# A change to a kernel

A Trainium2 kernel in raw Bass. Each change is traced through the code before it is run; then its result is given, and at the end why.

## The inputs

The reference program's inputs, by name, type and shape:

~~~text
L0_attn_hidden_states: float32 [1, 2048, 512]
L0_attn_w_qkv: float32 [1536, 512]
L0_attn_b_qkv: float32 [1536]
L0_ffn_gate_w: float32 [16, 512]
L0_ffn_sgate_w: float32 [1, 512]
L0_ffn_w13: float32 [16, 704, 512]
L0_ffn_w2: float32 [16, 512, 352]
L0_ffn_shared_gate_up_w: float32 [2816, 512]
L0_ffn_shared_down_w: float32 [512, 1408]
L0_c: float32 [1, 512]
L0_wmod: float32 [512, 3072]
~~~

## The kernel

This version passes the check below. Parts that the changes do not touch are left out, as marked.

~~~python
import numpy as np
import concourse.bass as bass
from concourse import mybir
from concourse.alu_op_type import AluOpType as ALU
from contextlib import ExitStack
F32 = mybir.dt.float32
F32R = mybir.dt.float32r
BF16 = mybir.dt.bfloat16
I32 = mybir.dt.int32
U32 = mybir.dt.uint32
ACT = mybir.ActivationFunctionType
X = mybir.AxisListType.X
P = 128
TOKENS = 2048
DIM = 512
HEADS = 16
HEAD = DIM // HEADS
KC = DIM // P
TT = TOKENS // P
EXPERTS = 16
TOP = 4
# ... lines 22 to 24 left out
MASKED = -1e30
def staged(eng, n, stages, period=2, peeled=0):
    leads = [lead for _, lead in stages]
    start, end = peeled - min(leads), n - max(leads)
    end -= (end - start) % period
    def step(s):
        for stage, lead in stages:
            if 0 <= s + lead < n:
                stage(s + lead, (s + lead) % period)
    for s in range(-max(leads), start):
        step(s)
    with eng.Fori(0, (end - start) // period) as i:
        for u in range(period):
            for stage, lead in stages:
                stage(period * i + (start + u + lead), (start + u + lead) % period)
    for s in range(end, n - min(leads)):
        step(s)
def settle(eng, settled):
    eng.sem_inc(settled, 1)
def tile_of(ap, t):
    if isinstance(t, int):
        return ap[:, t]
    return ap[:, bass.ds(t, 1)].squeeze(1)
def rows_of(dram, t, rows=P):
    return dram[bass.ds(t * rows, rows), :]
def norm_and_project(nc, persist, x, w_qkv_t, b_qkv, rope, c, w_mod_t):
    ctx = ExitStack()
    with ctx:
        def sb(name, shape, dt=F32):
            return ctx.enter_context(nc.sbuf_tensor(name, shape, dt))
        def sem(name):
            return ctx.enter_context(nc.semaphore(name))
# ... lines 57 to 62 left out
        c_rows = sb("c_rows", [P, KC, P])
        x_sb = sb("x_sb", [P, 2, DIM])
# ... lines 65 to 71 left out
        qk_cos = sb("qk_cos", [P, 2, 2 * DIM])
        qk_sin = sb("qk_sin", [P, 2 * DIM])
# ... lines 74 to 79 stand in the diff
        R, V = persist.R, persist.V
        sgn, mag = qk_sin[:, 0:DIM], qk_sin[:, DIM:2 * DIM]
# ... lines 82 to 84 left out
        w_mod = [flat_R[:, j * KC * DIM:(j + 1) * KC * DIM] for j in range(4)]
# ... lines 86 to 90 left out
        x_loaded = [sem(f"x_loaded{i}") for i in range(2)]
# ... lines 92 to 94 left out
        mod_ready = sem("mod_ready")
        w_hi_ready = sem("w_hi_ready")
        w_lo_ready = sem("w_lo_ready")
# ... lines 98 to 109 left out
        vec_step = sem("vec_step")
# ... lines 111 to 116 stand in the diff
        ident_ready = sem("ident_ready")
        block = ctx.enter_context(nc.Block())
        @block.sync
        def _(sync):
            sync.dma_start(cvec[:, 0, :], c).then_inc(c_loaded, 16)
            def load_mod(j):
                sync.dma_start(w_mod[j], w_mod_t[:, j].rearrange("p k n -> p (k n)")).then_inc(wmod_loaded[j], 16)
# ... lines 124 to 136 stand in the diff
            load_x(2, 0)
# ... lines 138 to 145 left out
        def _(pool):
            nc.gpsimd.memset(ident[:], 0.0).then_inc(ident_step, 1)
# ... lines 148 to 153 stand in the diff
                pool.wait_ge(xn_ready, t + 1)
                nc.gpsimd.tensor_tensor(h[:, u], h[:, u], mod[1], ALU.mult).then_inc(h_scaled, 1)
# ... lines 156 to 166 left out
        def _(act):
            act.wait_ge(c_loaded, 16)
# ... lines 169 to 190 stand in the diff
            nc.vector.tensor_scalar(cvec[:, 2], cvec[:, 1], 1.0, None, ALU.add).then_inc(vec_step, 1)
# ... lines 192 to 260 left out
        @block.tensor
        def _(pe):
# ... lines 263 to 284 stand in the diff
                    for k in range(KC):
                        ks = slice(k * P, (k + 1) * P)
                        ns = slice(n * DIM, (n + 1) * DIM)
                        for m, (a, b) in enumerate(((hT_lo, w_hi), (hT_hi, w_lo), (hT_hi, w_hi))):
# ... lines 289 to 322 stand in the diff
        if n in late:
            events.append(("O", late[n]))
        if n:
            events.append(("A", blocks[n - 1]))
# ... lines 327 to 360 stand in the diff
    with ctx:
        def sb(name, shape, dt=F32):
            return ctx.enter_context(nc.sbuf_tensor(name, shape, dt))
        def psum(name, shape):
            return ctx.enter_context(nc.psum_tensor(name, shape, F32))
# ... lines 366 to 392 stand in the diff
        x_taken = sem("x_taken")
# ... lines 394 to 399 left out
        p_used = sem("p_used")
# ... lines 401 to 462 stand in the diff
            def handle(eng, kind, q, u, e, ahead):
                if kind == "T":
# ... lines 465 to 468 left out
                elif kind == "S":
# ... lines 470 to 472 left out
                    nc.scalar.activation(probs[b][:, :, e["skip"]:], ps_s[b][:, :, e["skip"]:], ACT.Exp,
                                         scale=HEAD ** -0.5).then_inc(p_ready, 1)
# ... lines 475 to 492 stand in the diff
                    eng.wait_ge(m_ready, m + 1)
# ... lines 494 to 500 stand in the diff
                    eng.wait_ge(max_step, head * 2 + 1)
                    nc.vector.tensor_scalar(neg_max[:, 0], row_max[:], -1.0, None, ALU.mult).then_inc(max_step, 1)
# ... lines 503 to 512 stand in the diff
                    o = ps_x[:, 0:SLICE * 2 * (HEAD + 1)].rearrange("p (j h f) -> p j h f", h=2, f=HEAD + 1)
                    nc.vector.reciprocal(o_inv[:], o[:, :, :, HEAD:]).then_inc(inv_ready, 1)
# ... lines 515 to 519 left out
        @block.tensor
        def _(pe):
# ... lines 522 to 529 stand in the diff
                if kind == "T":
                    if e["g"] == 0 and e["kind"] == 0:
# ... lines 532 to 550 stand in the diff
                    eng.wait_ge(neg_ready, q * 2 + (e["hh"] + 1))
                    nc.tensor.transpose(ps_x[0:32, 0:P], neg_max[:].rearrange("p a t -> p (a t)").bitcast(F32),
                                        ident[:]).then_inc(x_ready, 1)
# ... lines 554 to 559 stand in the diff
                    qs = slice(e["s"] * DIM + skip, (e["s"] + 1) * DIM)
                    diagonal = e["kt"] >= SLICE * e["s"]
                    for hh in range(2):
# ... lines 563 to 569 stand in the diff
                    b, n, skip = e["b"] % 2, q * BLOCKS + e["b"], e["skip"]
                    eng.wait_ge(p_ready, n + (1 + CREDITS))
# ... lines 572 to 591 left out
def norm_and_route(nc, persist, x, gates_t):
    ctx = ExitStack()
    with ctx:
        def sb(name, shape, dt=F32):
            return ctx.enter_context(nc.sbuf_tensor(name, shape, dt))
        def sem(name):
            return ctx.enter_context(nc.semaphore(name))
        R, ident = persist.R, persist.ident
        h2T_hi, h2T_lo = persist.wide_hi, persist.wide_lo
        mod = sb("mod2", [P, 3, DIM])
# ... lines 602 to 605 left out
        x1 = sb("x1", [P, 2, DIM])
# ... lines 607 to 622 left out
        picked = sb("picked", [P, TT, TOP, EXPERTS])
# ... lines 624 to 632 left out
        slot_number = sb("slot_number", [P, TT, TOP])
# ... lines 634 to 637 left out
        tile_iota = sb("tile_iota", [P, SLOT_TILES, 1])
# ... lines 639 to 647 stand in the diff
        ps_g = ctx.enter_context(nc.psum_tensor("ps_g", [P, TT, LOGITS], F32))
# ... lines 649 to 651 left out
        x_loaded = [sem(f"x_in_loaded{i}") for i in range(2)]
# ... lines 653 to 671 left out
        exps_ready = sem("exps_ready")
# ... lines 673 to 684 stand in the diff
            sync.dma_start(mod[:], persist.mod_dram[:, 0:3]).then_inc(consts_loaded, 16)
# ... lines 686 to 701 left out
        def _(pool):
# ... lines 703 to 706 left out
            nc.gpsimd.iota(expert_iota[:], [[1, EXPERTS]], base=0, channel_multiplier=0,
                           allow_small_or_imprecise_dtypes=True).then_inc(const_ready, 1)
            nc.gpsimd.iota(full_iota[:], [[SLOTS, MOST]], base=0, channel_multiplier=0,
# ... lines 710 to 716 stand in the diff
            nc.gpsimd.affine_select(out=earlier_tok[:], in_=earlier_tok[:], compare_op=ALU.is_gt, fill=0.0, base=0,
                                    pattern=[[1, P]], channel_multiplier=-1).then_inc(const_ready, 1)
# ... lines 719 to 721 left out
            def modulate(t, u):
                pool.wait_ge(xn_ready, t + 1)
                nc.gpsimd.tensor_tensor(h2[:, u], h2[:, u], mod[:, 2], ALU.mult).then_inc(h2_scaled, 1)
                pool.wait_ge(h2_scaled, t + 1)
# ... lines 726 to 747 stand in the diff
            nc.scalar.activation(gate_hi[:], gate_raw[:], ACT.Copy).then_inc(gate_hi_ready, 1)
            def std(t, u):
# ... lines 750 to 767 left out
        def _(vec):
# ... lines 769 to 799 left out
            def then(instruction):
                steps[0] += 1
                instruction.then_inc(route_step, 1)
                vec.wait_ge(route_step, steps[0])
# ... lines 804 to 835 left out
            then(nc.vector.tensor_tensor(end_tile[:, 0], first_tile[:], n_tiles[:, 0], ALU.add))
            then(nc.vector.tensor_scalar(first_slot[:, 0], first_tile[:], float(SLOTS), None, ALU.mult))
# ... lines 838 to 844 stand in the diff
            then(nc.vector.tensor_scalar(tile_number[:], tile_number[:], float(EXPERTS - 1), None, ALU.min))
            then(nc.vector.tensor_copy(persist.tile_expert[:], tile_number[:]))
# ... lines 847 to 878 left out
CHUNKS = SHARED // P
SPANS = TOKENS // DIM
def shared_expert(nc, persist, w_shared_t):
    GU = KC * 2 * P
    ctx = ExitStack()
    with ctx:
        def sb(name, shape, dt=F32):
            return ctx.enter_context(nc.sbuf_tensor(name, shape, dt))
        def sem(name):
            return ctx.enter_context(nc.semaphore(name))
        h2T_hi, h2T_lo, total = persist.wide_hi, persist.wide_lo, persist.shared_sum
# ... lines 890 to 894 left out
        a_hi = [sb(f"sh_a_hi{i}", [P, DIM], F32R) for i in range(2)]
# ... lines 896 to 901 stand in the diff
        zeroed = sem("sh_zeroed")
# ... lines 903 to 909 left out
        block = ctx.enter_context(nc.Block())
        N = CHUNKS * SPANS
# ... lines 912 to 915 left out
        def _(sync):
            for j in range(2):
                sync.dma_start(raw[j][:], w_shared_t[j]).then_inc(loaded[j], 16)
            def load(j, u):
                sync.wait_ge(w_hi_ready, j - 1)
                sync.wait_ge(w_lo_ready, j - 1)
                sync.dma_start(raw[u][:], w_shared_t[bass.ds(j, 1)].rearrange("o p n -> p (o n)")).then_inc(loaded[u], 16)
            with sync.Fori(0, (CHUNKS - 2) // 2) as i:
# ... lines 924 to 929 stand in the diff
                act.wait_ge(loaded[u], 16 * (j // 2 + 1) if isinstance(j, int) else (j - u) * 8 + 16)
# ... lines 931 to 1001 left out
        def sb(name, shape, dt=F32):
            return ctx.enter_context(nc.sbuf_tensor(name, shape, dt))
        def sem(name):
            return ctx.enter_context(nc.semaphore(name))
        ident = persist.ident
# ... lines 1007 to 1025 left out
        ps_x = ctx.enter_context(nc.psum_tensor("ex_ps_x", [P, KC, SLOTS], F32))
# ... lines 1027 to 1050 left out
        block = ctx.enter_context(nc.Block())
        N = SLOT_TILES
        def arrivals(t, u, each=16):
# ... lines 1054 to 1075 left out
        def _(pool):
            pool.wait_ge(table_ready, 1)
            def gather(t, u):
                if not (isinstance(t, int) and t < 2):
                    pool.wait_ge(x_turned, t - 1)
                nc.gpsimd.tensor_copy(now[u][:], slot_tok[:, 2 * t:2 * t + 2] if isinstance(t, int) else
                                      slot_tok[:, bass.ds(2 * t, 2)]).then_inc(now_ready, 1)
                pool.wait_ge(now_ready, t + 1)
                settle(pool, persist.settled)
                for c in range(2):
                    pool.indirect_dma_start(rows[u][:, c], None, persist.h2_dram,
                                            bass.IndirectOffsetOnAxis(ap=now[u][:, c:c + 1], axis=0)
                                            ).then_inc(gathered[u], 16)
            staged(pool, N, [(gather, 2)], peeled=2)
# ... lines 1090 to 1190 left out
def combine(nc, persist, out):
    ctx = ExitStack()
    with ctx:
        def sb(name, shape, dt=F32):
# ... lines 1195 to 1236 stand in the diff
                for j in range(TOP):
                    pool.indirect_dma_start(picked[u][:, j], None, persist.y_dram,
# ... lines 1239 to 1268 stand in the diff
    def kept(name, shape, dt=F32):
        return nc.dram_tensor(name, shape, dt, kind="Internal").ap()
    persist = Kept()
    persist.mod_dram = kept("mod_dram", [P, 4, DIM])
    persist.x1_dram = kept("x1_dram", [TOKENS, DIM])
    persist.h2_dram = kept("h2_dram", [TOKENS, DIM])
    persist.slot_token = kept("slot_token", [SLOT_TILES * SLOTS, 1], I32)
    persist.y_dram = kept("y_dram", [SLOT_TILES * SLOTS, DIM])
    with ExitStack() as whole:
        persist.settled = whole.enter_context(nc.semaphore("settled"))
        def sb(stack, name, shape, dt=F32):
            return stack.enter_context(nc.sbuf_tensor(name, shape, dt))
# ... lines 1281 to 1288 stand in the diff
            persist.R = sb(attending, "R", [P, TT, 2 * DIM])
# ... lines 1290 to 1294 left out
        persist.shared_sum = sb(whole, "shared_sum", [P, TT, DIM])
# ... lines 1296 to 1341 left out
~~~

## The check

Each version is built for the chip and then run in the instruction-level simulator with its race detector on. The run must end, and the outputs must be finite and agree with the reference within bounds. A version can fail by a data race, a semaphore race, a deadlock, NaN or inf, wrong values, a read of memory that it has not written, or a refusal by the build. The simulator fills memory that was never written with NaN and refuses most reads of bytes that still belong to an earlier tile.

## Change 1, to the kernel above

~~~diff
--- before.py
+++ after.py
@@ -74,6 +74,7 @@
         ps_t = [ctx.enter_context(nc.psum_tensor(f"ps_t{i}", [P, DIM], F32)) for i in range(2)]
         ps_qkv = [ctx.enter_context(nc.psum_tensor(f"ps_qkv{i}", [P, E3], F32)) for i in range(2)]
         first_mod = sb("first_mod", [P, 2, DIM])
+        ps_mod = [ps_qkv[j // 3][:, (j % 3) * DIM:(j % 3 + 1) * DIM] for j in range(6)]
         later = qk[:].rearrange("p u (j n) -> p (u j) n", n=DIM)
         mod = [first_mod[:, 0], first_mod[:, 1], later[:, 0], later[:, 1], later[:, 2], later[:, 3]]
         ident = persist.ident
@@ -111,6 +112,7 @@
         pool_step = sem("pool_step")
         h_scaled = sem("h_scaled")
         ident_step = sem("ident_step")
+        const_step = sem("const_step")
         gate_step = sem("gate_step")
         gates_ready = sem("gates_ready")
         mod_kept = sem("mod_kept")
@@ -124,13 +126,15 @@
             load_mod(0)
             load_mod(1)
             sync.dma_start(x_sb[:, 0], x[0:P, :]).then_inc(x_loaded[0], 16)
+            sync.dma_start(x_sb[:, 1], x[P:2 * P, :]).then_inc(x_loaded[1], 16)
+            load_mod(2)
+            load_mod(3)
             for k in range(KC):
                 sync.dma_start(w_raw[k], w_qkv_t[:, k]).then_inc(w_loaded[k], 16)
             sync.dma_start(bias[:], b_qkv.partition_broadcast(P)).then_inc(tables_loaded, 16)
             sync.dma_start(rope_sb[:], rope).then_inc(tables_loaded, 16)
-            for j in range(2, 6):
-                load_mod(j)
-            sync.dma_start(x_sb[:, 1], x[P:2 * P, :]).then_inc(x_loaded[1], 16)
+            load_mod(4)
+            load_mod(5)
             def load_x(t, u):
                 sync.wait_ge(xn_ready, t - 1)
                 sync.dma_start(x_sb[:, u], rows_of(x, t)).then_inc(x_loaded[u], 16)
@@ -148,6 +152,20 @@
             pool.wait_ge(ident_step, 1)
             nc.gpsimd.affine_select(out=ident[:], in_=ident[:], compare_op=ALU.not_equal, fill=1.0, base=0,
                                     pattern=[[-1, P]], channel_multiplier=1).then_inc(ident_ready, 1)
+            ident_bf, mask, own_tile = persist.ident_bf, persist.mask, persist.own_tile
+            nc.gpsimd.memset(ident_bf[:], 0.0).then_inc(const_step, 1)
+            nc.gpsimd.memset(mask[:], 0.0).then_inc(const_step, 1)
+            nc.gpsimd.memset(own_tile[:], 0.0).then_inc(const_step, 1)
+            pool.wait_ge(const_step, 3)
+            nc.gpsimd.affine_select(out=ident_bf[:], in_=ident_bf[:], compare_op=ALU.not_equal, fill=1.0, base=0,
+                                    pattern=[[-1, P]], channel_multiplier=1)
+            nc.gpsimd.affine_select(out=mask[:], in_=mask[:], compare_op=ALU.is_ge, fill=MASKED, base=0,
+                                    pattern=[[-1, P]], channel_multiplier=1)
+            for part in range(2):
+                nc.gpsimd.affine_select(out=own_tile[:], in_=own_tile[:], compare_op=ALU.not_equal, fill=1.0,
+                                        base=-TT * part, pattern=[[-1, TT]],
+                                        channel_multiplier=1).then_inc(const_step, 1)
+                pool.wait_ge(const_step, 4 + part)
             pool.wait_ge(mod_ready, 2)
             pool.wait_ge(tables_loaded, 32)
             def modulate(t, u):
@@ -169,22 +187,23 @@
             nc.scalar.activation(cvec[:, 1], cvec[:, 0], ACT.Exp, scale=-1.0).then_inc(c_exp, 1)
             def evacuate_mod(j):
                 act.wait_ge(mod_summed, j + 1)
-                nc.scalar.activation(mod[j], ps_t[j % 2][:], ACT.Copy,
+                nc.scalar.activation(mod[j], ps_mod[j], ACT.Copy,
                                      bias=1.0 if j in (1, 4) else 0.0).then_inc(mod_ready, 1)
             for k in range(KC):
                 if k < 2:
                     evacuate_mod(k)
                 act.wait_ge(w_loaded[k], 16)
                 nc.scalar.activation(w_hi[:, k], w_raw[k], ACT.Copy).then_inc(w_hi_ready, 1)
-            for j in range(2, 6):
-                evacuate_mod(j)
             def std(t, u):
                 act.wait_ge(var_ready, t + 1)
                 nc.scalar.activation(small[:, 1:2], small[:, 0:1], ACT.Sqrt).then_inc(std_ready, 1)
             def split_hi(t, u):
                 act.wait_ge(hT_summed, t + 1)
                 nc.scalar.activation(hT_hi[:, u], ps_t[u][:], ACT.Copy).then_inc(hT_hi_ready, 1)
-            staged(act, TT, [(std, 2), (split_hi, 1)])
+                if isinstance(t, int) and t == 0:
+                    for j in range(2, 6):
+                        evacuate_mod(j)
+            staged(act, TT, [(std, 2), (split_hi, 1)], peeled=1)
         @block.vector
         def _(vec):
             vec.wait_ge(c_exp, 1)
@@ -263,22 +282,25 @@
             pe.wait_ge(c_ready, 1)
             def modulation(j):
                 pe.wait_ge(wmod_loaded[j], 16)
-                if j >= 2:
-                    pe.wait_ge(mod_ready, j - 1)
                 for k in range(KC):
-                    last = nc.tensor.matmul(ps_t[j % 2][:], c_rows[:, k], w_mod[j][:, k * DIM:(k + 1) * DIM],
+                    last = nc.tensor.matmul(ps_mod[j], c_rows[:, k], w_mod[j][:, k * DIM:(k + 1) * DIM],
                                             start=k == 0, stop=k == KC - 1)
                 last.then_inc(mod_summed, 1)
-            for j in range(6):
+            for j in range(4):
                 modulation(j)
             pe.wait_ge(ident_ready, 1)
-            pe.wait_ge(mod_ready, 6)
             def transpose_h(t, u):
                 pe.wait_ge(h_ready, t + 1)
                 for k in range(KC):
                     last = nc.tensor.transpose(ps_t[u][:, k * P:(k + 1) * P], h[:, u, k * P:(k + 1) * P], ident[:])
                 last.then_inc(hT_summed, 1)
+                if isinstance(t, int) and t == 0:
+                    modulation(4)
+                    modulation(5)
             def project(t, u):
+                if isinstance(t, int) and t == 0:
+                    pe.wait_ge(mod_ready, 6)
+                    pe.wait_ge(w_lo_ready, KC)
                 pe.wait_ge(hT_lo_ready, t + 1)
                 pe.wait_ge(qkv_read, t + 1)
                 for n in range(3):
@@ -289,34 +311,44 @@
                             last = nc.tensor.matmul(ps_qkv[u][:, ns], a[:, u, ks], b[:, k, ns],
                                                     start=k == 0 and m == 0, stop=k == KC - 1 and m == 2)
                 last.then_inc(qkv_summed, 1)
-            pe.wait_ge(w_lo_ready, KC)
             pe.sem_inc(qkv_read, 2)
-            staged(pe, TT, [(transpose_h, 1), (project, 0)])
+            staged(pe, TT, [(transpose_h, 1), (project, 0)], peeled=1)
 PAIRS = HEADS // 2
+AHEAD = 1.06
+BEHIND_SLICE = 1.5
 SLICE = 4
 STACK = 3 * HEAD
 def prepare_events():
-    events, m = [], 0
-    for hh in range(2):
-        for g in range(TT // SLICE):
-            for kind in range(2):
-                events.append(("T", dict(hh=hh, kind=kind, g=g)))
-            for qt in range(SLICE * g, SLICE * g + SLICE):
-                end = (qt + 1) * P
-                for n, start in enumerate(range(0, end, DIM)):
-                    stop = min(start + DIM, end)
-                    wide = start if stop - start >= 2 * P or start == 0 else start - P
-                    events.append(("M", dict(hh=hh, qt=qt, n=n, start=start, stop=stop, wide=wide, m=m)))
-                    m += 1
-        events.append(("N", dict(hh=hh, seen=m)))
-    return events, m
-def attend_events():
+    GROUPS = TT // SLICE
+    groups = [(hh, g) for hh in range(2) for g in range(GROUPS)]
+    turn = [[("T", dict(hh=hh, kind=kind, g=g)) for kind in range(2)] for hh, g in groups] + [[]]
+    events, m = list(turn[0]), 0
+    for (hh, g), coming in zip(groups, turn[1:]):
+        scores = []
+        for qt in range(SLICE * g, SLICE * g + SLICE):
+            end = (qt + 1) * P
+            for n, start in enumerate(range(0, end, DIM)):
+                stop = min(start + DIM, end)
+                wide = start if stop - start >= 2 * P or start == 0 else start - P
+                scores.append(("M", dict(hh=hh, g=g, qt=qt, n=n, start=start, stop=stop, wide=wide, m=m)))
+                m += 1
+        if hh == 1 and g == 0:
+            places = ((4, coming[1]), (2, ("N", dict(hh=0))), (1, coming[0]))
+        else:
+            places = tuple(zip((len(scores) // 2 + 1, 1), reversed(coming)))
+        for place, event in places:
+            scores.insert(place, event)
+        events += scores
+        if g == GROUPS - 1:
+            events.append(("R", dict(hh=hh, seen=m)))
+    return events + [("N", dict(hh=1))], m
+def attend_events(first=False, last=False):
     events, b, blocks = [], 0, []
     for s in range(TT // SLICE):
         for kt in range(SLICE * (s + 1)):
             blocks.append(dict(b=b, s=s, kt=kt, skip=max(0, kt - SLICE * s) * P, last=kt == SLICE * (s + 1) - 1))
             b += 1
-    late = {}
+    late = {} if first else {2: dict(s=TT // SLICE - 1, carried=True)}
     for n in range(len(blocks) + 1):
         if n < len(blocks):
             events.append(("S", blocks[n]))
@@ -327,34 +359,39 @@
             if blocks[n - 1]["last"]:
                 events.append(("E", dict(s=blocks[n - 1]["s"], blocks=n)))
                 late[n + 2] = dict(s=blocks[n - 1]["s"])
-    events += [("O", e) for n, e in late.items() if n > len(blocks)]
+    if last:
+        events += [("O", e) for n, e in late.items() if n > len(blocks)]
     return events, b
 def merged(prepare, attend):
-    cost = {"T": 0.25, "M": 1.0, "N": 0.5}
-    total = sum(cost[k] for k, _ in prepare)
-    work = [1 - e["skip"] / DIM / 2 for k, e in attend if k == "S"]
-    out, left, spent, done, n = [], list(prepare), 0.0, 0.0, 0
+    def cost(kind, e):
+        return max(e["stop"] - e["wide"], P) / DIM + 0.1 if kind == "M" else {"T": 0.4, "N": 0.4, "R": 1.2}[kind]
+    def share(kind, e):
+        return {"S": 0.35, "A": 0.65}.get(kind, 0.0) * (1 - e["skip"] / DIM / 2) if kind in "SA" else 0.0
+    total, work = sum(cost(k, e) for k, e in prepare), sum(share(k, e) for k, e in attend)
+    out, left, spent, done = [], list(prepare), 0.0, 0.0
     for kind, e in attend:
         out.append((kind, e))
-        if kind == "S":
-            done += work[n] / sum(work)
-            n += 1
-            while left and spent < total * min(1.0, done * 1.03):
-                spent += cost[left[0][0]]
-                out.append(left.pop(0))
+        done += share(kind, e) / work
+        more = BEHIND_SLICE if kind == "E" else 0.0
+        while left and spent < total * min(1.0, done * AHEAD) + more:
+            spent += cost(*left[0])
+            out.append(left.pop(0))
     return out + left
 def numbered(events):
-    out, use = [], 0
+    out, use, turned = [], 0, {}
     for kind, e in events:
-        out.append((kind, dict(e, use=use)))
+        out.append((kind, dict(e, use=use, turned=turned.get((e["hh"], e["g"])) if kind == "M" else 0)))
         use += kind in "TNO"
+        if kind == "T":
+            turned[e["hh"], e["g"]] = use
     return out, use
 def attention(nc, persist):
     prepare, M_UNITS = prepare_events()
-    attend, BLOCKS = attend_events()
-    both, STEP_USES = numbered(merged(prepare, attend))
+    first, BLOCKS = attend_events(first=True)
+    first, _ = numbered(merged(prepare, first))
+    both, STEP_USES = numbered(merged(prepare, attend_events()[0]))
+    last, _ = numbered(attend_events(last=True)[0])
     prepare, FIRST_USES = numbered(prepare)
-    attend, _ = numbered(attend)
     SLICES = TT // SLICE
     CREDITS = 2
     ctx = ExitStack()
@@ -366,27 +403,23 @@
         def sem(name):
             return ctx.enter_context(nc.semaphore(name))
         R, V, ident = persist.R, persist.V, persist.ident
+        ident_bf, mask, own_tile = persist.ident_bf, persist.mask, persist.own_tile
         qT = [[persist.wide_hi[:, 2 * i + j] for j in range(2)] for i in range(2)]
         kT = [[persist.wide_lo[:, 2 * i + j] for j in range(2)] for i in range(2)]
-        stack = [sb("k_stack", [P, TT, STACK], F32R), sb("q_stack", [P, TT, STACK], F32R)]
+        stack = [[sb(f"{name}_stack{hh}", [P, TT, STACK], F32R) for name in "kq"] for hh in range(2)]
         v_pair = [sb(f"v_pair{i}", [P, TT, 2, HEAD + 1]) for i in range(2)]
         probs = [sb(f"probs{i}", [P, 2, DIM]) for i in range(2)]
         part_max = sb("part_max", [P, TT, SLICE])
         row_max = sb("row_max", [P, TT])
         neg_max = sb("neg_max", [P, 2, TT], F32R)
-        own_tile = sb("own_tile", [32, TT, P], BF16)
-        ident_bf = sb("ident_bf", [P, P], BF16)
-        mask_qk = sb("mask_qk", [P, P], BF16)
-        mask_kq = sb("mask_kq", [P, P], BF16)
         o_sb = sb("o_sb", [HEAD + 1, 2, DIM])
         o_inv = sb("o_inv", [P, SLICE, 2, 1])
         ps_s = [psum(f"ps_s{i}", [P, 2, DIM]) for i in range(2)]
         ps_m = [psum(f"ps_m{i}", [P, DIM]) for i in range(2)]
         ps_o = psum("ps_o", [P, DIM])
         ps_x = psum("ps_x", [P, DIM])
-        const_step = sem("const_step")
-        const_ready = sem("const_ready")
         rows_set = sem("rows_set")
+        part_set = sem("part_set")
         stack_ready = sem("stack_ready")
         v_ready = sem("v_ready")
         x_ready = sem("x_ready")
@@ -401,62 +434,54 @@
         o_taken = sem("o_taken")
         inv_ready = sem("inv_ready")
         block = ctx.enter_context(nc.Block())
+        BUILD = 6
+        def build(eng, q, hh):
+            done = (q * 2 + hh) * BUILD
+            for kind, (parts, low) in enumerate((((0, 1), 2), ((0, 2), 1))):
+                col = (1 - kind) * DIM + q * (2 * HEAD) + hh * HEAD
+                src = R[:, :, bass.ds(col, HEAD)]
+                dst = [stack[hh][kind][:, :, n * HEAD:(n + 1) * HEAD] for n in range(3)]
+                for n in parts:
+                    eng.tensor_copy(dst[n], src).then_inc(stack_ready, 1)
+                eng.wait_ge(stack_ready, done + 3 * kind + 2)
+                settle(eng, persist.settled)
+                eng.tensor_tensor(dst[low], src, dst[0].bitcast(F32), ALU.subtract).then_inc(stack_ready, 1)
         def walk(handle):
             def run(eng):
                 def step(p, u, events):
                     for kind, e in events:
-                        ahead = FIRST_USES + p * STEP_USES + e["use"]
-                        if kind in "TMN":
+                        ahead = FIRST_USES + e["use"] if events is first else p * STEP_USES + (FIRST_USES - 1 + e["use"])
+                        if kind in "TMRN":
                             handle(eng, kind, p + 1, 1 - u, e, ahead)
+                        elif "carried" in e:
+                            handle(eng, kind, p - 1, 1 - u, e, ahead)
                         else:
                             handle(eng, kind, p, u, e, ahead)
                 for kind, e in prepare:
                     handle(eng, kind, 0, 0, e, e["use"])
-                with eng.Fori(0, PAIRS // 2 - 1) as i:
-                    for u in (0, 1):
-                        step(2 * i + u, u, both)
+                step(0, 0, first)
+                with eng.Fori(0, PAIRS // 2 - 2) as i:
+                    for u in (1, 0):
+                        step(2 * i + (2 - u), u, both)
+                step(PAIRS - 3, 1, both)
                 step(PAIRS - 2, 0, both)
-                step(PAIRS - 1, 1, attend)
+                step(PAIRS - 1, 1, last)
             return run
         @block.gpsimd
         def _(pool):
-            nc.gpsimd.memset(own_tile[:], 0.0).then_inc(const_step, 1)
-            nc.gpsimd.memset(ident_bf[:], 0.0).then_inc(const_step, 1)
-            nc.gpsimd.memset(mask_qk[:], 0.0).then_inc(const_step, 1)
-            nc.gpsimd.memset(mask_kq[:], 0.0).then_inc(const_step, 1)
-            BUILD = 6
-            def build(q, hh):
-                done = (q * 2 + hh) * BUILD
-                for kind, (parts, low) in enumerate((((0, 1), 2), ((0, 2), 1))):
-                    col = (1 - kind) * DIM + q * (2 * HEAD) + hh * HEAD
-                    src = R[:, :, bass.ds(col, HEAD)]
-                    dst = [stack[kind][:, :, n * HEAD:(n + 1) * HEAD] for n in range(3)]
-                    for n in parts:
-                        nc.gpsimd.tensor_copy(dst[n], src).then_inc(stack_ready, 1)
-                    pool.wait_ge(stack_ready, done + 3 * kind + 2)
-                    settle(pool, persist.settled)
-                    nc.gpsimd.tensor_tensor(dst[low], src, dst[0].bitcast(F32), ALU.subtract).then_inc(stack_ready, 1)
-            pool.wait_ge(const_step, 4)
-            build(0, 0)
-            nc.gpsimd.affine_select(out=ident_bf[:], in_=ident_bf[:], compare_op=ALU.not_equal, fill=1.0, base=0,
-                                    pattern=[[-1, P]], channel_multiplier=1).then_inc(const_ready, 1)
-            nc.gpsimd.affine_select(out=mask_qk[:], in_=mask_qk[:], compare_op=ALU.is_ge, fill=MASKED, base=0,
-                                    pattern=[[-1, P]], channel_multiplier=1).then_inc(const_ready, 1)
-            nc.gpsimd.affine_select(out=mask_kq[:], in_=mask_kq[:], compare_op=ALU.is_ge, fill=MASKED, base=0,
-                                    pattern=[[1, P]], channel_multiplier=-1).then_inc(const_ready, 1)
-            for part in range(2):
-                nc.gpsimd.affine_select(out=own_tile[:], in_=own_tile[:], compare_op=ALU.not_equal, fill=1.0,
-                                        base=-TT * part, pattern=[[-1, TT], [0, P]],
-                                        channel_multiplier=1).then_inc(const_ready, 1)
-                pool.wait_ge(const_ready, 4 + part)
             def handle(eng, kind, q, u, e, ahead):
                 if kind == "T" and e["g"] == TT // SLICE - 1 and e["kind"] == 1:
                     eng.wait_ge(x_ready, ahead + 1)
                     if e["hh"] == 0:
                         nc.gpsimd.tensor_copy(v_pair[u][:], V[:, :, bass.ds(q * 2, 2), :]).then_inc(v_ready, 1)
-                        build(q, 1)
-                    elif not isinstance(q, int) or q < PAIRS - 1:
-                        build(q + 1, 0)
+                    if not isinstance(q, int) or q < PAIRS - 1:
+                        build(nc.gpsimd, q + 1, e["hh"])
+            for i in range(2):
+                for j in range(2):
+                    nc.gpsimd.memset(kT[i][j][STACK:P, :].bitcast(F32), 1.0).then_inc(rows_set, 1)
+            pool.wait_ge(rows_set, 4)
+            pool.wait_ge(stack_ready, BUILD)
+            build(nc.gpsimd, 0, 1)
             walk(handle)(pool)
         @block.scalar
         def _(act):
@@ -475,18 +500,13 @@
                 elif kind == "E":
                     eng.wait_ge(p_used, q * BLOCKS + (e["blocks"] + CREDITS))
                     eng.wait_ge(x_ready, ahead)
-                    for hh in range(2):
-                        nc.scalar.activation(o_sb[:, hh], ps_o[64 * hh:64 * hh + HEAD + 1, :],
-                                             ACT.Copy).then_inc(o_taken, 1)
+                    nc.scalar.activation(o_sb[:, 0], ps_o[0:HEAD + 1, :], ACT.Copy).then_inc(o_taken, 1)
             walk(handle)(act)
         @block.vector
         def _(vec):
-            for i in range(2):
-                for j in range(2):
-                    nc.vector.memset(kT[i][j][STACK:P, :].bitcast(F32), 1.0).then_inc(rows_set, 1)
-            nc.vector.memset(part_max[:], -3e38).then_inc(rows_set, 1)
-            vec.wait_ge(rows_set, 5)
-            vec.wait_ge(const_ready, 5)
+            build(nc.vector, 0, 0)
+            nc.vector.memset(part_max[:], -3e38).then_inc(part_set, 1)
+            vec.wait_ge(part_set, 1)
             def handle(eng, kind, q, u, e, ahead):
                 if kind == "M":
                     m = q * M_UNITS + e["m"]
@@ -494,7 +514,7 @@
                     nc.vector.reduce_max(part_max[:, e["qt"], e["n"]:e["n"] + 1],
                                          ps_m[e["m"] % 2][:, e["start"] - e["wide"]:e["stop"] - e["wide"]],
                                          X).then_inc(m_taken, 1)
-                elif kind == "N":
+                elif kind == "R":
                     head = q * 2 + e["hh"]
                     eng.wait_ge(m_taken, q * M_UNITS + (e["seen"] + CREDITS))
                     nc.vector.reduce_max(row_max[:], part_max[:], X).then_inc(max_step, 1)
@@ -503,10 +523,16 @@
                     eng.wait_ge(max_step, head * 2 + 2)
                     nc.vector.scalar_tensor_tensor(neg_max[:, 1], row_max[:], -1.0, neg_max[:, 0].bitcast(F32),
                                                    ALU.mult, ALU.subtract).then_inc(neg_ready, 1)
+                elif kind == "N":
                     eng.wait_ge(x_ready, ahead + 1)
                     nc.vector.tensor_tensor(qT[u][e["hh"]][STACK:P, :].rearrange("p (t n) -> p t n", n=P),
-                                            ps_x[0:32, 0:P].unsqueeze(1).to_broadcast([32, TT, P]), own_tile[:],
+                                            ps_x[0:32, 0:P].unsqueeze(1).to_broadcast([32, TT, P]),
+                                            own_tile[:].unsqueeze(2).to_broadcast([32, TT, P]),
                                             ALU.mult).then_inc(x_taken, 1)
+                elif kind == "E":
+                    eng.wait_ge(p_used, q * BLOCKS + (e["blocks"] + CREDITS))
+                    eng.wait_ge(x_ready, ahead)
+                    nc.vector.tensor_copy(o_sb[:, 1], ps_o[64:64 + HEAD + 1, :]).then_inc(o_taken, 1)
                 elif kind == "O":
                     s = e["s"]
                     eng.wait_ge(x_ready, ahead + 1)
@@ -522,8 +548,6 @@
             pe.sem_inc(m_taken, CREDITS)
             pe.sem_inc(p_ready, CREDITS)
             pe.sem_inc(p_used, CREDITS)
-            pe.wait_ge(const_ready, 5)
-            pe.wait_ge(rows_set, 5)
             def handle(eng, kind, q, u, e, ahead):
                 if kind in "TNO":
                     eng.wait_ge(x_taken, ahead)
@@ -532,19 +556,19 @@
                         eng.wait_ge(stack_ready, (q * 2 + (e["hh"] + 1)) * 6)
                     for j in range(SLICE):
                         last = nc.tensor.transpose(ps_x[0:STACK, j * P:(j + 1) * P],
-                                                   stack[e["kind"]][:, SLICE * e["g"] + j, :].bitcast(F32), ident[:])
+                                                   stack[e["hh"]][e["kind"]][:, SLICE * e["g"] + j, :].bitcast(F32), ident[:])
                     last.then_inc(x_ready, 1)
                 elif kind == "M":
                     m, start, stop = q * M_UNITS + e["m"], e["wide"], e["stop"]
                     qs = slice(e["qt"] * P, (e["qt"] + 1) * P)
                     bank = ps_m[e["m"] % 2]
                     diagonal = stop == (e["qt"] + 1) * P
-                    eng.wait_ge(x_taken, ahead)
+                    eng.wait_ge(x_taken, ahead - e["use"] + e["turned"])
                     eng.wait_ge(m_taken, m + 1)
                     last = nc.tensor.matmul(bank[:, 0:stop - start], qT[u][e["hh"]][0:STACK, qs],
                                             kT[u][e["hh"]][0:STACK, start:stop], start=True, stop=not diagonal)
                     if diagonal:
-                        last = nc.tensor.matmul(bank[:, stop - start - P:stop - start], ident_bf[:], mask_qk[:],
+                        last = nc.tensor.matmul(bank[:, stop - start - P:stop - start], ident_bf[:], mask[:],
                                                 start=False, stop=True)
                     last.then_inc(m_ready, 1)
                 elif kind == "N":
@@ -554,6 +578,7 @@
                 elif kind == "S":
                     b, n, skip = e["b"] % 2, q * BLOCKS + e["b"], e["skip"]
                     if e["b"] == 0:
+                        eng.wait_ge(rows_set, 4)
                         eng.wait_ge(x_taken, ahead)
                         eng.wait_ge(v_ready, q + 1)
                     eng.wait_ge(p_ready, n + 1)
@@ -563,7 +588,7 @@
                         last = nc.tensor.matmul(ps_s[b][:, hh, skip:], kT[u][hh][:, e["kt"] * P:(e["kt"] + 1) * P],
                                                 qT[u][hh][:, qs], start=True, stop=not diagonal)
                         if diagonal:
-                            last = nc.tensor.matmul(ps_s[b][:, hh, skip:skip + P], ident_bf[:], mask_kq[:],
+                            last = nc.tensor.matmul(ps_s[b][:, hh, skip:skip + P], mask[:], ident_bf[:],
                                                     start=False, stop=True)
                     last.then_inc(s_ready, 1)
                 elif kind == "A":
@@ -639,9 +664,6 @@
         before = sb("before", [P, EXPERTS, EXPERTS])
         earlier_tok = sb("earlier_tok", [P, P], BF16)
         ones_bf = sb("ones_bf", [P, P], BF16)
-        token_id = sb("token_id", [P, TT], I32)
-        put_slot = sb("put_slot", [P, 2, TOP], I32)
-        put_token = sb("put_token", [P, 2, 1], I32)
         no_token = sb("no_token", [P, SLOT_TILES * 2], I32)
         ps_t = [ctx.enter_context(nc.psum_tensor(f"ps_h{i}", [P, DIM], F32)) for i in range(2)]
         ps_l = [ctx.enter_context(nc.psum_tensor(f"ps_l{i}", [P, DIM], F32)) for i in range(2)]
@@ -673,12 +695,9 @@
         route_step = sem("route_step")
         member_ready = sem("member_ready")
         counted = sem("counted")
-        slots_ready = sem("slots_ready")
         const_step = sem("const2_step")
         const_ready = sem("const2_ready")
-        put_copied = sem("put_copied")
         cleared = sem("cleared")
-        put = [sem(f"put{i}") for i in range(2)]
         block = ctx.enter_context(nc.Block())
         @block.sync
         def _(sync):
@@ -710,7 +729,7 @@
                            allow_small_or_imprecise_dtypes=True).then_inc(const_ready, 1)
             nc.gpsimd.iota(tile_iota[:], [[1, SLOT_TILES]], base=0, channel_multiplier=0,
                            allow_small_or_imprecise_dtypes=True).then_inc(const_ready, 1)
-            nc.gpsimd.iota(token_id[:], [[P, TT]], base=0, channel_multiplier=1).then_inc(const_ready, 1)
+            nc.gpsimd.iota(persist.token_id[:], [[P, TT]], base=0, channel_multiplier=1).then_inc(const_ready, 1)
             pool.wait_ge(const_step, 2)
             nc.gpsimd.affine_select(out=before[:], in_=before[:], compare_op=ALU.is_gt, fill=0.0, base=0,
                                     pattern=[[1, EXPERTS], [-1, EXPERTS]], channel_multiplier=0).then_inc(const_ready, 1)
@@ -726,22 +745,6 @@
                 nc.gpsimd.tensor_tensor(h2[:, u], h2[:, u], mod[:, 1], ALU.add).then_inc(h2_ready, 1)
             staged(pool, TT, [(modulate, 2)])
             pool.wait_ge(cleared, 16)
-            pool.wait_ge(slots_ready, 1)
-            def enter(t, u):
-                done = 16 * TOP * (t // 2) if isinstance(t, int) else (t - u) * (8 * TOP)
-                pool.wait_ge(put[u], done)
-                nc.gpsimd.tensor_copy(put_slot[:, u], tile_of(persist.slots, t)).then_inc(put_copied, 1)
-                nc.gpsimd.tensor_copy(put_token[:, u], token_id[:, t:t + 1] if isinstance(t, int) else
-                                      token_id[:, bass.ds(t, 1)]).then_inc(put_copied, 1)
-                pool.wait_ge(put_copied, 2 * t + 2)
-                settle(pool, persist.settled)
-                for j in range(TOP):
-                    pool.indirect_dma_start(persist.slot_token,
-                                            bass.IndirectOffsetOnAxis(ap=put_slot[:, u, j:j + 1], axis=0),
-                                            put_token[:, u], None).then_inc(put[u], 16)
-            staged(pool, TT, [(enter, 0)])
-            for u in range(2):
-                pool.wait_ge(put[u], 16 * TOP * (TT // 2))
         @block.scalar
         def _(act):
             act.wait_ge(consts_loaded, 32)
@@ -838,7 +841,7 @@
             then(nc.vector.tensor_tensor(slot_of[:], ps_pos[:], first_slot[:].to_broadcast([P, TT, EXPERTS]), ALU.add))
             then(nc.vector.tensor_tensor(picked[:], chosen[:], slot_of[:].unsqueeze(2).to_broadcast(each), ALU.mult))
             then(nc.vector.reduce_sum(slot_number[:], picked[:], X))
-            nc.vector.tensor_copy(persist.slots[:], slot_number[:]).then_inc(slots_ready, 1)
+            then(nc.vector.tensor_copy(persist.slots[:], slot_number[:]))
             tall = [P, SLOT_TILES, EXPERTS]
             then(nc.vector.tensor_tensor(passed[:], end_tile[:].to_broadcast(tall), tile_iota[:].to_broadcast(tall), ALU.is_le))
             then(nc.vector.reduce_sum(tile_number[:], passed[:], X))
@@ -896,6 +899,10 @@
         a_lo = [sb(f"sh_a_lo{i}", [P, DIM], F32R) for i in range(2)]
         ps_gu = [ctx.enter_context(nc.psum_tensor(f"ps_gu{i}", [P, 2, DIM], F32)) for i in range(2)]
         ps_y = [ctx.enter_context(nc.psum_tensor(f"ps_y{i}", [P, DIM], F32)) for i in range(4)]
+        put_slot = [sb(f"put_slot{i}", [P, TOP], I32) for i in range(2)]
+        put_token = [sb(f"put_token{i}", [P, 1], I32) for i in range(2)]
+        put_copied = sem("put_copied")
+        put = [sem(f"put{i}") for i in range(2)]
         loaded = [sem(f"sh_loaded{i}") for i in range(2)]
         w_hi_ready = sem("sh_hi_ready")
         w_lo_ready = sem("sh_lo_ready")
@@ -924,6 +931,23 @@
                 for u in (0, 1):
                     load(2 * i + 2 + u, u)
             load(CHUNKS - 1, 0)
+        @block.gpsimd
+        def _(pool):
+            def enter(t, u):
+                if not (isinstance(t, int) and t < 2):
+                    pool.wait_ge(put[u], 16 * TOP * (t // 2) if isinstance(t, int) else (t - u) * (8 * TOP))
+                nc.gpsimd.tensor_copy(put_slot[u][:], tile_of(persist.slots, t)).then_inc(put_copied, 1)
+                nc.gpsimd.tensor_copy(put_token[u][:], persist.token_id[:, t:t + 1] if isinstance(t, int) else
+                                      persist.token_id[:, bass.ds(t, 1)]).then_inc(put_copied, 1)
+                pool.wait_ge(put_copied, 2 * t + 2)
+                settle(pool, persist.settled)
+                for j in range(TOP):
+                    pool.indirect_dma_start(persist.slot_token,
+                                            bass.IndirectOffsetOnAxis(ap=put_slot[u][:, j:j + 1], axis=0),
+                                            put_token[u][:], None).then_inc(put[u], 16)
+            staged(pool, TT, [(enter, 0)], peeled=2)
+            for u in range(2):
+                pool.wait_ge(put[u], 16 * TOP * (TT // 2))
         @block.scalar
         def _(act):
             def split_weights(j, u):
@@ -1195,42 +1219,43 @@
             return ctx.enter_context(nc.sbuf_tensor(name, shape, dt))
         def sem(name):
             return ctx.enter_context(nc.semaphore(name))
+        RING = 4
         gate_b = sb("gate_b", [P, DIM])
-        at = [sb(f"at{i}", [P, TOP], I32) for i in range(2)]
-        picked = [sb(f"picked_rows{i}", [P, TOP, DIM]) for i in range(2)]
-        x1 = [sb(f"x1_in{i}", [P, DIM]) for i in range(2)]
-        mixed = [sb(f"mixed{i}", [P, DIM]) for i in range(2)]
-        result = [sb(f"result{i}", [P, DIM]) for i in range(2)]
+        at = [sb(f"at{i}", [P, TOP], I32) for i in range(RING)]
+        picked = [sb(f"picked_rows{i}", [P, TOP, DIM]) for i in range(RING)]
+        x1 = [sb(f"x1_in{i}", [P, DIM]) for i in range(RING)]
+        mixed = [sb(f"mixed{i}", [P, DIM]) for i in range(RING)]
+        result = [sb(f"result{i}", [P, DIM]) for i in range(RING)]
         gate_loaded = sem("gate_b_loaded")
-        x1_loaded = [sem(f"x1_loaded{i}") for i in range(2)]
+        x1_loaded = [sem(f"x1_loaded{i}") for i in range(RING)]
         at_ready = sem("at_ready")
-        picked_in = [sem(f"picked_in{i}") for i in range(2)]
+        picked_in = [sem(f"picked_in{i}") for i in range(RING)]
+        mix_base = sem("mix_base")
         mix_step = sem("mix_step")
         gated = sem("gated")
         result_ready = sem("result_ready")
-        stored = [sem(f"stored{i}") for i in range(2)]
+        stored = [sem(f"stored{i}") for i in range(RING)]
         block = ctx.enter_context(nc.Block())
-        MIX = 1 + TOP
         def arrivals(t, u, each=16):
-            return each * (t // 2 + 1) if isinstance(t, int) else (t - u) * (each // 2) + each
+            return each * (t // RING + 1) if isinstance(t, int) else (t - u) * (each // RING) + each
         @block.sync
         def _(sync):
             sync.dma_start(gate_b[:], persist.mod_dram[:, 3]).then_inc(gate_loaded, 16)
             def load(t, u):
-                if not (isinstance(t, int) and t < 2):
-                    sync.wait_ge(result_ready, t - 1)
+                if not (isinstance(t, int) and t < RING):
+                    sync.wait_ge(result_ready, t + (1 - RING))
                 sync.dma_start(x1[u][:], rows_of(persist.x1_dram, t)).then_inc(x1_loaded[u], 16)
             def store(t, u):
                 sync.wait_ge(result_ready, t + 1)
                 sync.dma_start(rows_of(out, t), result[u][:]).then_inc(stored[u], 16)
-            staged(sync, TT, [(load, 1), (store, -1)])
-            for u in range(2):
-                sync.wait_ge(stored[u], 16 * (TT // 2))
+            staged(sync, TT, [(load, 2), (store, -1)], RING, peeled=RING)
+            for u in range(RING):
+                sync.wait_ge(stored[u], 16 * (TT // RING))
         @block.gpsimd
         def _(pool):
             def gather(t, u):
-                if not (isinstance(t, int) and t < 2):
-                    pool.wait_ge(mix_step, MIX * t - MIX)
+                if not (isinstance(t, int) and t < RING):
+                    pool.wait_ge(mix_step, TOP * t - TOP * (RING - 1))
                 nc.gpsimd.tensor_copy(at[u][:], tile_of(persist.slots, t)).then_inc(at_ready, 1)
                 pool.wait_ge(at_ready, t + 1)
                 settle(pool, persist.settled)
@@ -1239,30 +1264,36 @@
                                             bass.IndirectOffsetOnAxis(ap=at[u][:, j:j + 1], axis=0)
                                             ).then_inc(picked_in[u], 16)
             pool.wait_ge(gate_loaded, 16)
-            staged(pool, TT, [(gather, 1)], peeled=2)
+            staged(pool, TT, [(gather, 1)], RING, peeled=RING)
+        @block.scalar
+        def _(act):
+            def scale_shared(t, u):
+                if not (isinstance(t, int) and t < RING):
+                    act.wait_ge(gated, t + (1 - RING))
+                gate = persist.shared_gate[:, t:t + 1] if isinstance(t, int) else persist.shared_gate[:, bass.ds(t, 1)]
+                nc.scalar.activation(mixed[u][:], tile_of(persist.shared_sum, t), ACT.Copy, scale=gate).then_inc(mix_base, 1)
+            staged(act, TT, [(scale_shared, 0)], RING, peeled=RING)
         @block.vector
         def _(vec):
             vec.wait_ge(gate_loaded, 16)
+            def add_expert(t, u, j):
+                vec.wait_ge(mix_step, t * TOP + j)
+                nc.vector.scalar_tensor_tensor(mixed[u][:], picked[u][:, j], tile_of(persist.top_weight, t)[:, j:j + 1],
+                                               mixed[u][:], ALU.mult, ALU.add).then_inc(mix_step, 1)
             def mix(t, u):
-                s = t * MIX
-                if not (isinstance(t, int) and t < 2):
-                    vec.wait_ge(gated, t - 1)
-                gate = persist.shared_gate[:, t:t + 1] if isinstance(t, int) else persist.shared_gate[:, bass.ds(t, 1)]
-                nc.vector.tensor_scalar(mixed[u][:], tile_of(persist.shared_sum, t), gate, None, ALU.mult).then_inc(mix_step, 1)
+                vec.wait_ge(mix_base, t + 1)
                 vec.wait_ge(picked_in[u], arrivals(t, u, 16 * TOP))
-                for j in range(TOP):
-                    vec.wait_ge(mix_step, s + (j + 1))
-                    nc.vector.scalar_tensor_tensor(mixed[u][:], picked[u][:, j], tile_of(persist.top_weight, t)[:, j:j + 1],
-                                                   mixed[u][:], ALU.mult, ALU.add).then_inc(mix_step, 1)
-            def finish(t, u):
-                vec.wait_ge(mix_step, MIX * t + MIX)
-                if not (isinstance(t, int) and t < 2):
+                add_expert(t, u, 0)
+            def gate_result(t, u):
+                if not (isinstance(t, int) and t < RING):
                     vec.wait_ge(stored[u], arrivals(t, u) - 16)
                 nc.vector.tensor_tensor(result[u][:], mixed[u][:], gate_b[:], ALU.mult).then_inc(gated, 1)
+            def add_residual(t, u):
                 vec.wait_ge(gated, t + 1)
                 vec.wait_ge(x1_loaded[u], arrivals(t, u))
                 nc.vector.tensor_tensor(result[u][:], result[u][:], x1[u][:], ALU.add).then_inc(result_ready, 1)
-            staged(vec, TT, [(mix, 0), (finish, -1)])
+            staged(vec, TT, [(mix, 0), (gate_result, -1), (lambda t, u: add_expert(t, u, 1), 0), (add_residual, -1),
+                             (lambda t, u: add_expert(t, u, 2), 0), (lambda t, u: add_expert(t, u, 3), 0)], RING, peeled=RING)
 class Kept:
     pass
 def adaln_block(nc, x, w_qkv_t, b_qkv, rope, c, w_mod_t, gates_t, w_shared_t, w_experts, w_tails, out):
@@ -1281,8 +1312,12 @@
         persist.wide_hi = sb(whole, "wide_hi", [P, KC, TOKENS], F32R)
         persist.wide_lo = sb(whole, "wide_lo", [P, KC, TOKENS], F32R)
         persist.ident = sb(whole, "ident", [P, P])
+        persist.ident_bf = sb(whole, "ident_bf", [P, P], BF16)
+        persist.mask = sb(whole, "mask", [P, P], BF16)
+        persist.own_tile = sb(whole, "own_tile", [32, TT], BF16)
         persist.top_weight = sb(whole, "top_weight", [P, TT, 8])
         persist.slots = sb(whole, "slots", [P, TT, TOP], I32)
+        persist.token_id = sb(whole, "token_id", [P, TT], I32)
         persist.shared_gate = sb(whole, "shared_gate", [P, TT])
         persist.tile_expert = sb(whole, "tile_expert", [P, SLOT_TILES], I32)
         with ExitStack() as attending:
~~~

### Trace

1. Hunks in order.
- norm_and_project: `ps_mod` views on `ps_qkv`, `const_step`, load order, pool constants, evacuations of mods 2..5 moved into act `split_hi`, modulations 4 and 5 into PE `transpose_h`.
- Events: `prepare_events`, `attend_events`, `merged`, `numbered` rewritten, with a new kind R and a carried O.
- attention: four stacks, one mask, small `own_tile`, `build` on vector or pool, `o_sb` halves filled by two engines.
- norm_and_route and shared_expert: the slot-token scatter moves to the later block.
- combine: RING of 4, act makes `mixed`, vector stages interleave.
- Persistent tensors: `ident_bf`, `mask`, `own_tile`, `token_id`.

2. PSUM of the modulation. `ps_t` takes 2 banks and two `ps_qkv` of 1536 floats take 3 each, 8 in all. `ps_mod[j]` gives each j its own bank. `project(0)` waits `mod_ready` 6 before overwriting them. PE order: modulations 0..3, transpose 0, modulations 4 and 5, transpose 1, project 0. With `peeled=1`, start is 1 and end is 15, so t = 0 is an int in both stages. Act: std(0), std(1), split_hi(0), then evacuations 2..5. split_hi(0) needs only `hT_summed` 1. No cycle in printed lines. Where `w_mod[4]` and `w_mod[5]` live, and where vector waits on `mod_kept`, is left out.

3. Pool constants. Three memsets bring `const_step` to 3, which is waited. The `ident_bf` and `mask` selects carry no increment. The `own_tile` selects follow on the same Pool queue and their counts 4 and 5 are waited. Each Q7 core takes instructions in order, so count 5 also covers the two earlier ones.

4. Mask direction. `mask[p,f]` keeps 0 where p >= f. The S product is `mask.T @ ident_bf`, so entry [k,q] is `mask[q,k]`, zero where q >= k. That equals the old `mask_kq`.

5. Builds. Vector's build(0,0) takes `stack_ready` to 6, with waits at 2 and 5. Pool waits `BUILD`, then build(0,1) waits 8 and 11 and ends at 12. At T with hh=0, g=3, kind=1 of q=0, pool waits that transpose, then builds (1,0) from 12 to 18. PE asks (1*2+1)*6 = 18. Stack hh is rewritten only after its last transpose.

6. Use counts. `first` holds one O fewer than `both`. Step 1 should start at FIRST_USES + STEP_USES - 1, and the formula gives exactly that. M waits the count after its own group's second T, and insertion keeps kind 0 before kind 1. For hh=1, g=0 the order is s0, T0, s1, N, s2, s3, T1. R(hh=1) comes after N(hh=0), whose `x_ready` wait protects `neg_max`.

7. Is there a bank conflict on `ps_o`? HEAD is 32. Act reads partitions 0..32, quadrants 0 and 1. Vector reads 64..96, quadrants 2 and 3. The Trainium skill's PSUM page says different quadrants of one bank may be accessed at once, so these reads do not collide.

8. Attention space in bytes. R 65536, the two wide tensors 65536, V (taken as sixteen heads of 33 floats) 33792: 164864. Stacks 24576, v_pair 8448, probs 8192, maxima 448, o_sb 4096, o_inv 32: 45792. Ident 512, ident_bf 256, mask 256, own_tile 32, top_weight 512, slots 256, token_id 64, gate 64: 1952. The sum is 212608 plus `tile_expert`. SLOT_TILES is left out. A tile gathers 2 x 128 rows, so 8192 entries plus a remainder per expert suggest about 48 tiles, 192 bytes. The total is near 212800 against about 208 KiB. It fits narrowly; any unseen reservation is an open risk.

9. Scatter in shared_expert. Loop trips start at t=2, waiting (2-0)*32 = 64, all four DMAs of t=0. At t=3, u=1 it is 64 again. The final wait is 16*4*8 = 512. `slots`, `token_id` and the cleared table come from the earlier block. The buffers are protected.

10. combine, sync and pool. Sync: start 5, end 14 lowered to 13, two trips of four. load(4) waits `result_ready` 1. Gather(4) waits `mix_step` 4, all experts of t=0; gather(15) waits 48, all experts of t=11. Arrivals at t=5, u=1: 4*4+16 = 32, the second arrival. These close.

11. combine, act. scale_shared(4) waits `gated` 1, so `mixed[0]` was read by gate_result(0). Copy with a [P,1] scale is an allowed ACTIVATE operand. mix(t) waits `mix_base` t+1.

12. combine, vector. Old `finish` held `vec.wait_ge(mix_step, MIX * t + MIX)`; `gate_result` has no such wait. What orders add_expert(t,3), which writes `mixed[u]`, before gate_result(t), which reads it? Trip s=1: mix(1) runs add_expert(1,0) with a wait on `mix_step` 1*4+0 = 4, the completion of add_expert(0,3); then gate_result(0) reads. Closed by the neighbour. Middle s=8: add_expert(8,0) waits 32, then gate_result(7) reads. Also closed.

13. Last trips. Leads are 0 and -1, start = 4+1 = 5, end = 16-0 = 16, minus 11%4 = 3, giving 13. The tail is `range(13, 17)`. Step 15: mix(15), gate_result(14), add_expert(15,1), add_residual(14), add_expert(15,2), add_expert(15,3) with a wait of 63. Step 16: `0 <= s + lead < n` drops every lead-0 stage, leaving gate_result(15) and add_residual(15). So add_expert(15,3) writes `mixed[3]`, raising `mix_step` to 64 at completion, and the next vector instruction reads `mixed[3]`. Its only wait is `stored[3]` at 64-16 = 48, met by the stores of tiles 3, 7 and 11. Nobody waits for 64.

14. Does queue order rescue it? The Trainium skill's VectorE page says the DRAIN does not make a same-engine read-after-write safe, with stale tail columns measured. No vector instruction stands between writer and reader. The wait on `stored[3]` can already be satisfied and proves nothing about the expert sum. The pair stays unordered.

15. add_residual(15) waits `gated` 16 and `x1_loaded`, so the `result` access is ordered. The gap is solely the read of `mixed[3]` at t=15.

16. Weighing. The unwaited read at step 16 is certain on every schedule and in plain sight. Tight attention space and unseen aliases of `w_mod[4]` and `w_mod[5]` are only possible. Forecast: the race detector should report a vector read-after-write on `mixed3` at the end of combine.

Verdict before the run: it fails with a data race (chance of passing: 7 in 100).

### Result

The version failed with a data race.

~~~text
RaceCondition: Single-core race (core 0)
READ(mixed3) without proper synchronization with prior op WRITE(mixed3) which is DVE instruction #2029, but this READ is only synchronized with DVE instructions through #2028.
Prior Instruction I-12370 : DVE TensorScalarPtr wait:S[mix_step]>=63 out=[dt.float32@mixed3_set:[[512, 128], [1, 512]]] in=[dt.float32@picked_rows3_set+1536:[[2048, 128], [1, 512]], dt.float32@top_weight_set+123:[[128, 128], [1, 1]], dt.float32@mixed3_set:[[512, 128], [1, 512]]] op0=AluOpType.mult reverse0=False op1=AluOpType.add reverse1=False apply_transpose=False is_tensor_scalar_addr=False is_scalar_tensor_tensor=True is_tensor_tensor_scan=False negate_second_output=False  update:S[mix_step]++1
Current Instruction I-12372 : DVE TensorTensor wait:S[stored3]>=48 out=[dt.float32@result3_set:[[512, 128], [1, 512]]] in=[dt.float32@mixed3_set:[[512, 128], [1, 512]], dt.float32@gate_b_set:[[512, 128], [1, 512]]] op=AluOpType.mult  update:S[gated]++1
~~~

## Trying a fix

Steps 12 to 14 found this. The prior write is `add_expert(15, u, 3)`, waiting `mix_step` 63; the current read of `mixed3` is `gate_result(15, u)`, waiting only `stored3` 48. It needs `mix_step` 64, the wait lost with `finish`; in `gate_result` it covers every tile.

~~~diff
--- before.py
+++ after.py
@@ -1286,4 +1286,5 @@
                 add_expert(t, u, 0)
             def gate_result(t, u):
+                vec.wait_ge(mix_step, t * TOP + TOP)
                 if not (isinstance(t, int) and t < RING):
                     vec.wait_ge(stored[u], arrivals(t, u) - 16)
~~~

For t=15 the wait asks 64, the completion of `add_expert(15, u, 3)`. Earlier tiles ask 4t+4, which `add_expert(t+1, u, 0)` has already awaited, so no deadlock arises; its own increment is ordered after the counted ones, so it is no semaphore race. No space is added. The race stood in the last step of `combine`, so little code remains behind it; the main risk left is wrong values from the reordered attention events. Chance of passing: 90 in 100.

The patched version passed the check.

The pass confirms that the wait for `mix_step` at 64 orders the read of `mixed3` at t = 15; the patched version was not run on a chip. The patch cures the fault. For t = 0 to 14 the count was already awaited, so it adds no order there, gives up no overlap and keeps the whole change. The same wait only at t = `TT - 1` would also do.

## Why change 1 failed

The rule behind the message: a vector read must be ordered behind an earlier vector write of the same bytes by a wait or an explicit drain. Before the change, `finish` gave it for every tile with `vec.wait_ge(mix_step, MIX * t + MIX)`, whatever stage stood in front of it. After the change only a stage of the next tile gave it, and the last tile has none.

On a chip: the VectorE page says queue order and the DRAIN do not make a same-engine read-after-write safe. Its stale tensor case reads the tail of a tile just written. A full-tile read in the writer's own order, as here, is not measured there, so harm is possible but unproven; not run.

The trace in hindsight. Step 13 decided it by peeling the tail, and it holds; step 12 correctly showed why earlier trips are covered. Step 8 rested on an assumed shape of V and a guessed SLOT_TILES of about 48; the run shows that the build accepted the space. Step 2 left the placement of `w_mod[4]` and `w_mod[5]` open; the patched version, whose only difference is the added wait, shows no fault there in the simulator.

To carry over. When stages of a software pipeline are interleaved and a consumer's own wait is dropped because a later tile's stage waits for it, run the last step by hand, where that stage no longer exists.
